# A change to a kernel

A Trainium2 kernel in Tile. Each change is traced through the code before it is run; then its result is given, and at the end why.

## The inputs

From the reference program:

~~~python
kernel_name = 'mk_gnn_resnorm_d4_gnn_r32_69cb88'
~~~

The reference program's inputs, by name, type and shape:

~~~text
x: float32 [3125, 128]
src: int32 [103125]
dst: int32 [103125]
edge_weight: float32 [103125]
L0_gnn_weight: float32 [128, 128]
L0_gnn_b: float32 [128]
L1_gnn_W: float32 [128, 128]
L1_gnn_att_src: float32 [4, 32]
L1_gnn_att_dst: float32 [4, 32]
L1_gnn_gat_bias: float32 [128]
L1_gnn_skip_W: float32 [128, 128]
L1_gnn_skip_b: float32 [128]
L1_gnn_ln_g: float32 [128]
L1_gnn_ln_b: float32 [128]
L2_gnn_Wq: float32 [128, 128]
L2_gnn_Wk: float32 [128, 128]
L2_gnn_Wv: float32 [128, 128]
L2_gnn_Wo: float32 [128, 128]
L3_gnn_w1_l: float32 [128, 256]
L3_gnn_w1_r: float32 [128, 256]
L3_gnn_b1: float32 [256]
L3_gnn_w2_l: float32 [256, 128]
L3_gnn_w2_r: float32 [256, 128]
L3_gnn_b2: float32 [128]
~~~

## The kernel

This version passes the check below. Parts that the changes do not touch are left out, as marked.

~~~python
from contextlib import ExitStack, contextmanager, nullcontext
import concourse.bass as bass
from concourse import mybir
from concourse.masks import make_identity
from concourse._compat import with_exitstack
F32 = mybir.dt.float32
BF16 = mybir.dt.bfloat16
F16 = mybir.dt.float16
F32R = mybir.dt.float32r
I32 = mybir.dt.int32
AF = mybir.ActivationFunctionType
OP = mybir.AluOpType
AX = mybir.AxisListType
PSUM = bass.MemoryType.PSUM
P = 128
N = 3125
NB = 25
NP = NB * P
# ... lines 19 to 28 left out
H, C = 4, 32
# ... lines 30 to 34 left out
):
    nc = tc.nc
    cst = ctx.enter_context(tc.tile_pool(name="cst", bufs=1))
# ... lines 38 to 41 left out
    ident = cst.tile([P, P], F32, name="ident")
    make_identity(nc, ident)
# ... lines 44 to 59 left out
    with ExitStack() as st:
# ... lines 61 to 87 left out
        nc.vector.tensor_tensor(
            away, spare[:, None, :].to_broadcast([P, KC // G, G]),
# ... lines 90 to 106 left out
        for s, a in enumerate((l1_as, l1_ad)):
            for h in range(H):
                nc.scalar.dma_start(att[h * C : (h + 1) * C, s, h : h + 1], a[h, :].rearrange("(c o) -> c o", o=1))
# ... lines 110 to 120 left out
        for s in range(KC // G):
            kr = kps.tile([P, G * P], F32, name="kr")
            wr_ps = kps.tile([P, G * P], F32, name="wr_ps")
            for q in range(G):
                c = s * G + q
                cols = slice(q * P, (q + 1) * P)
                nc.tensor.transpose(kr[:, cols], key[:, c : c + 1].to_broadcast([P, P]), ident)
                nc.tensor.transpose(wr_ps[:, cols], w_f[:, c : c + 1].to_broadcast([P, P]), ident)
# ... lines 129 to 149 left out
            for q in range(G):
# ... lines 151 to 154 left out
                for e in adds:
                    tc.declare_no_dep(d.ins, e.ins, reason="rows differ within a group")
# ... lines 157 to 165 left out
    def transposed(ps, o, i):
        for b0, n in GB:
            t = ps.tile([P, 512], F32, name="tr")
            for k in range(n):
                nc.tensor.transpose(t[:, k * P : (k + 1) * P], i[:, b0 + k, :], ident)
            copy(o[:, b0 * P : (b0 + n) * P], t[:, : n * P])
    def added_back(ps, o, i, plus):
        for b0, n in GB:
            t = ps.tile([P, 512], F32, name="tr")
            for k in range(n):
                nc.tensor.transpose(t[:, k * P : (k + 1) * P], i[:, (b0 + k) * P : (b0 + k + 1) * P], ident)
# ... lines 177 to 191 left out
    def layer_norm(o, i):
        with tc.tile_pool(name="ln", bufs=1) as lp:
# ... lines 194 to 205 left out
    with ExitStack() as st:
        fp = st.enter_context(tc.tile_pool(name="fp0", bufs=1))
        cp = st.enter_context(tc.tile_pool(name="cp0", bufs=2))
# ... lines 209 to 214 left out
        rows = table[0 : NP * NP, :].rearrange("(i p j) t -> i p (j t)", p=P, j=NP)
        for i in range(NB):
            cw = cp.tile([P, NP, 2], F32, name="cw")
            after_all(nc.sync.dma_start(cw.rearrange("p j t -> p (j t)"), rows[i]), adds)
            for k, (c, n) in enumerate(CH):
                nc.tensor.matmul(acc[:, k, :n], nm[:, i, :], cw[:, c : c + n, 1], start=(i == 0), stop=(i == NB - 1))
            cc = cp.tile([P, NP], F32, name="cc")
            nc.scalar.activation(cc, cw[:, :, 0], AF.Copy, accum_out=deg[:, i : i + 1])
# ... lines 223 to 228 left out
    with ExitStack() as st:
# ... lines 230 to 232 left out
        with tc.tile_pool(name="fp1", bufs=1) as fp, tc.tile_pool(name="ps1", bufs=4, space=PSUM) as ps:
# ... lines 234 to 241 left out
            nc.vector.tensor_tensor(r, r, both[:, None, :].to_broadcast([P, NB, P]), OP.add)
            wide = fp.tile([P, H, P], F32, name="wide")
            for h in range(H):
                nc.vector.tensor_copy(wide[:, h, :], att[:, 0, h : h + 1].to_broadcast([P, P]))
# ... lines 246 to 250 left out
        cp = st.enter_context(tc.tile_pool(name="cp1", bufs=2))
# ... lines 252 to 254 left out
        def counts(i):
            cc = cp.tile([P, NP], F32, name="cc")
            nc.sync.dma_start(cc, cd[i])
            own = cc[:, i * P : (i + 1) * P]
            nc.vector.tensor_tensor(own, own, ident, OP.add)
            no = cp.tile([P, NP], BF16, name="no")
# ... lines 261 to 263 left out
        def weights(i, h, cc, no, z):
            t = cp.tile([P, NP], F32, name="t")
# ... lines 266 to 272 left out
            e = cp.tile([P, NP], F32, name="e")
# ... lines 274 to 278 left out
        def gather(h, e, acc):
            for b0, n in GB:
                tr = ps.tile([P, 512], F32, name="tr")
                for k in range(n):
                    nc.tensor.transpose(tr[:, k * P : (k + 1) * P], e[:, (b0 + k) * P : (b0 + k + 1) * P], ident)
                eT = sp.tile([P, 512], F32, name="eT", bufs=4)
                nc.scalar.copy(eT[:, : n * P], tr[:, : n * P])
                for k in range(n):
                    b = b0 + k
                    nc.tensor.matmul(
                        acc[h * C : (h + 1) * C, :P], nm[:, b, h * C : (h + 1) * C], eT[:, k * P : (k + 1) * P],
                        start=(b == 0), stop=(b == NB - 1),
                    )
        def finish(i, z, acc):
# ... lines 293 to 295 left out
            nc.tensor.transpose(tr[:, :P], aT, ident)
            nc.vector.tensor_scalar(z, z, 1e-16, None, OP.add)
            nc.vector.reciprocal(z, z)
            for h in range(H):
                o = r[:, i, h * C : (h + 1) * C]
                nc.vector.scalar_tensor_tensor(o, tr[:, h * C : (h + 1) * C], z[:, h : h + 1], o, OP.mult, OP.add)
# ... lines 302 to 315 left out
    nc.vector.tensor_tensor(r, r, g_row[:, None, :].to_broadcast([P, NB, P]), OP.mult)
    nc.vector.tensor_tensor(r, r, b_row[:, None, :].to_broadcast([P, NB, P]), OP.add)
# ... lines 318 to 320 left out
    with ExitStack() as st:
# ... lines 322 to 324 left out
        with tc.tile_pool(name="fp2", bufs=1) as fp, tc.tile_pool(name="ps2", bufs=4, space=PSUM) as ps:
# ... lines 326 to 332 left out
        cp = st.enter_context(tc.tile_pool(name="cp2", bufs=2))
# ... lines 334 to 337 left out
        for i in range(NB):
            cc = cp.tile([P, NP], F32, name="cc")
            nc.sync.dma_start(cc, cd[i])
            no = cp.tile([P, NP], BF16, name="no")
            nc.gpsimd.tensor_scalar(no, cc, 0.0, -BIG, OP.is_equal, OP.mult)
            t = cp.tile([P, NP], F32, name="t")
# ... lines 344 to 359 left out
            ct = cp.tile([P, NB, P], F32, name="ct")
            for b0, n in GB:
                tr = ps.tile([P, 512], F32, name="tr")
                for k in range(n):
                    nc.tensor.transpose(tr[:, k * P : (k + 1) * P], cc[:, (b0 + k) * P : (b0 + k + 1) * P], ident)
                copy(ct[:, b0 : b0 + n, :].rearrange("p b d -> p (b d)"), tr[:, : n * P])
            nc.sync.dma_start(ctd[:, :, i * P : (i + 1) * P].rearrange("b p d -> p b d"), ct)
            for b0, n in GB:
                tr = ps.tile([P, 512], F32, name="tr")
                for k in range(n):
                    nc.tensor.transpose(tr[:, k * P : (k + 1) * P], t[:, (b0 + k) * P : (b0 + k + 1) * P], ident)
# ... lines 371 to 378 left out
    with ExitStack() as st:
        fp = st.enter_context(tc.tile_pool(name="fp3", bufs=1))
        cp = st.enter_context(tc.tile_pool(name="cp3", bufs=3))
# ... lines 382 to 387 left out
        for b0, n in GB:
            t = ps.tile([P, 512], F32, name="tr")
            for k in range(n):
                nc.tensor.transpose(t[:, k * P : (k + 1) * P], rdeg[:, b0 + k : b0 + k + 1].to_broadcast([P, P]), ident)
            copy(rdr[:, b0 * P : (b0 + n) * P], t[:, : n * P])
        def mean(o, i):
            acc = ap.tile([P, len(CH), 512], F32, name="acc")
            for b in range(NB):
                ct = cp.tile([P, NP], F32, name="ct")
                nc.sync.dma_start(ct, ctd[b])
                for k, (c, n) in enumerate(CH):
                    nc.tensor.matmul(acc[:, k, :n], i[:, b, :], ct[:, c : c + n], start=(b == 0), stop=(b == NB - 1))
            for k, (c, n) in enumerate(CH):
                nc.vector.tensor_tensor(o[:, c : c + n], acc[:, k, :n], rdr[:, c : c + n], OP.mult)
        xT = fp.tile([P, NP], F32, name="xT")
        transposed(ps, xT, x)
        aT = fp.tile([P, NP], F32, name="aT")
        mean(aT, x)
        uT = fp.tile([P, 2, NP], F32, name="uT")
        for f in range(2):
            for c, n in CH:
                t = ps.tile([P, 512], F32, name="tr")
                nc.tensor.matmul(t[:, :n], w1l[:, f * P : (f + 1) * P], aT[:, c : c + n], start=True, stop=False)
                nc.tensor.matmul(t[:, :n], w1r[:, f * P : (f + 1) * P], xT[:, c : c + n], start=False, stop=True)
                nc.scalar.activation(uT[:, f, c : c + n], t[:, :n], AF.Relu, bias=b1[:, f : f + 1])
        for b0, n in GB:
            t = ps.tile([P, 512], F32, name="tr")
            for k in range(n):
                for f in range(2):
                    nc.tensor.matmul(
                        t[:, k * P : (k + 1) * P], uT[:, f, (b0 + k) * P : (b0 + k + 1) * P], w2l[:, f, :],
                        start=(f == 0), stop=(f == 1),
                    )
            copy(nm[:, b0 : b0 + n, :].rearrange("p b d -> p (b d)"), t[:, : n * P])
        vT = fp.tile([P, NP], F32, name="vT")
        for c, n in CH:
            t = ps.tile([P, 512], F32, name="tr")
            for f in range(2):
                nc.tensor.matmul(t[:, :n], w2r[:, f, :], uT[:, f, c : c + n], start=(f == 0), stop=(f == 1))
            copy(vT[:, c : c + n], t[:, :n])
        mean(aT, nm)
        nc.vector.tensor_tensor(aT, aT, vT, OP.add)
        nc.scalar.activation(aT, aT, AF.Sigmoid, bias=b2)
        added_back(ps, r, aT, x)
    layer_norm(x, r)
    nc.sync.dma_start(out[0 : NF * P, :].rearrange("(b p) d -> p b d", p=P), x[:, 0:NF, :])
    nc.sync.dma_start(out[NF * P : N, :], x[0:NR, NF, :])
ER = 816
EW = 256
WN = 5
NW = 640
NG = 5
BW = 16
KW = WN * NB
NBT = NW // BW
# ... lines 443 to 449 stand in the diff
UP = 2.0**60
WS = 2.0**15
GM = 40.0
IG = [(0, 12), (12, 13)]
QG = [(0, 12), (12, 13)]
GN = 13
LN = N - (NB - 1) * P
GT = [(0, 4), (4, 4), (8, 4), (12, 4), (16, 4), (20, 2), (22, 2), (24, 1)]
NE = N + 1
CN = [(c, min(512, NE - c)) for c in range(0, NE, 512)]
CW = NE - 3 * 512
SN = [[(0, 512), (512, 512), (1024, 512)], [(0, 398), (398, 398), (796, 398), (1194, 395)]]
@with_exitstack
def fast_path(
    ctx, tc, flag, x_in, src, dst, ew, l0_w, l0_b, l1_w, l1_as, l1_ad, l1_gb, l1_sw, l1_sb, l1_g, l1_b,
    l2_wq, l2_wk, l2_wv, l2_wo, l3_w1l, l3_w1r, l3_b1, l3_w2l, l3_w2r, l3_b2, out,
):
    nc = tc.nc
    cst = ctx.enter_context(tc.tile_pool(name="f_cst", bufs=1))
    dram = ctx.enter_context(tc.tile_pool(name="f_dram", bufs=1, space=bass.MemoryType.DRAM))
    ctd = dram.tile([NB, P, NP], BF16, name="f_ctd")
    wd = dram.tile([NP, NP], F32, name="wd")
    ident = cst.tile([P, P], F32, name="f_ident")
    ident_b = cst.tile([P, P], BF16, name="ident_b")
    ones = cst.tile([P, P], F32, name="ones")
    nc.vector.memset(ones, 1.0)
    x = cst.tile([P, NB, P], F32, name="f_x")
    deg = cst.tile([P, NB], F32, name="f_deg")
    good = cst.tile([P, 5], F32, name="good")
    whole = cst.tile([P, 4], F32, name="whole")
    m_all = cst.tile([P, 1], F32, name="m_all")
    nc.vector.memset(m_all, 0.0)
    rr = [0]
    def copy(o, i):
        rr[0] ^= 1
        if rr[0]:
            nc.scalar.copy(o, i)
        else:
            nc.vector.tensor_copy(o, i)
    def load(name, ap, shape):
        t = cst.tile(shape, F32, name=name)
        with tc.issue_after(x_load.ins):
            nc.sync.dma_start(t, ap)
        return t
    def row(name, v, n):
# ... lines 495 to 507 left out
    zps = zero.enter_context(tc.tile_pool(name="f_zps", bufs=1, space=PSUM))
# ... lines 509 to 514 left out
    cps = three.enter_context(tc.tile_pool(name="f_cps", bufs=3, space=PSUM))
# ... lines 516 to 519 left out
    with ExitStack() as st:
# ... lines 521 to 533 left out
        make_identity(nc, ident)
# ... lines 535 to 548 left out
        prep.append(nc.vector.tensor_copy(diff[:, 0:1], ident[:, 0:1]))
        prep.append(nc.vector.tensor_tensor(diff[:, 1:], ident[:, 1:], ident[:, 0 : P - 1], OP.subtract))
# ... lines 551 to 554 left out
        prep.append(nc.vector.tensor_copy(ident_b, ident))
# ... lines 556 to 565 left out
        dk = zps.tile([P, RR + 1], F32, name="dk", tag="acc0")
# ... lines 567 to 573 left out
        def first_rows(g0, g1):
# ... lines 575 to 578 left out
            g = slice(g0, g1)
            nc.vector.tensor_tensor(
                less[:, g], wr[:, g, 0:RR], thr[:, g, None].to_broadcast([P, n, RR]), OP.is_lt
# ... lines 582 to 616 left out
    def keys_of(kid, kic, wei):
        k_ = ep.tile([P, 4, P], BF16, name="k_")
        w_ = ep.tile([P, 2, P], F32, name="w_", bufs=2)
        t = cps.tile([P, 4, P], F32, name="t", tag="cw")
        for h in range(2):
            nc.tensor.transpose(t[:, h, :], kid[:, h * P : (h + 1) * P], ident)
            last = nc.tensor.transpose(t[:, 2 + h, :], kic[:, h * P : (h + 1) * P], ident)
        nc.scalar.copy(k_, t)
        t = cps.tile([P, 4, P], F32, name="t", tag="cw")
        for h in range(2):
            with tc.issue_after(last.ins):
                tip["t"] = nc.tensor.transpose(t[:, h, :], wei[:, h * P : (h + 1) * P], ident)
        nc.scalar.activation(w_, t[:, 0:2, :], AF.Copy, scale=WS)
        return k_, w_
    def each(i, h):
        return i[:, h, :].rearrange("p (b w) -> p b w", w=BW)
    def pairs(i, h):
        return each(i, h)[:, :, :, None].to_broadcast([P, P // BW, BW, 2])
    def spread_keys(k_, w_):
        kd2 = kp.tile([P, P // BW, 2, BW, 2], BF16, name="kd2")
        kc2 = kp.tile([P, P // BW, 2, BW, 2], BF16, name="kc2")
        w2 = [kp.tile([P, P // BW, 2, BW, 2], F16, name=f"w2_{s}") for s in range(2)]
# ... lines 639 to 648 left out
    def second_parts(kd2, kc2, w2, wt):
        for h in range(2):
            tip["keys"] = nc.scalar.copy(w2[1][:, :, h, :, :], pairs(wt, h))
        return kd2, kc2, w2, wt
    tip = {}
    @contextmanager
    def behind(*names):
        with ExitStack() as st:
            for n in names:
                if n in tip:
                    st.enter_context(tc.issue_after(tip[n].ins))
            yield
# ... lines 661 to 676 left out
    for s, a in enumerate((l1_as, l1_ad)):
        for h in range(H):
            with tc.issue_after(x_load.ins):
                nc.sync.dma_start(att[h * C : (h + 1) * C, s * H + h : s * H + h + 1], a[h, :].rearrange("(c o) -> c o", o=1))
# ... lines 681 to 700 left out
    def products_of_weights():
        nc.gpsimd.tensor_tensor(both, gb_row, sb_row, OP.add)
        tw = {}
        for name, w in (("l1", l1_wt), ("q", wqt), ("k", wkt), ("v", wvt)):
            t = zps.tile([P, P], F32, name="trw", tag="acc3")
            nc.tensor.transpose(t, w, ident)
            tw[name] = ep.tile([P, P], F32, name="tw_" + name)
            nc.scalar.copy(tw[name], t)
        t = zps.tile([P, P], F32, name="trw", tag="acc3")
        nc.tensor.matmul(t[:, 0 : 2 * H], tw["l1"], att, start=True, stop=True)
        nc.scalar.copy(watt, t[:, 0 : 2 * H])
        t = zps.tile([P, P], F32, name="trw", tag="acc3")
        nc.tensor.matmul(t, tw["q"], tw["k"], start=True, stop=True)
        nc.scalar.copy(wyv[:, 0:P], t)
        t = zps.tile([P, P], F32, name="trw", tag="acc3")
        nc.tensor.matmul(t, tw["v"], wot, start=True, stop=True)
        nc.scalar.copy(wyv[:, P:], t)
    def xw_of(b0, n):
        t = zps.tile([P, 512], F32, name="trx", tag="acc0")
        for k in range(n):
            nc.tensor.transpose(t[:, k * P : (k + 1) * P], x[:, b0 + k, :], ident)
        xT = ep.tile([P, 512], F32, name="f_xTb")
        nc.scalar.copy(xT[:, : n * P], t[:, : n * P])
        t = zps.tile([P, 512], F32, name="trx", tag="acc2")
        for k in range(n):
            nc.tensor.matmul(t[:, k * P : (k + 1) * P], xT[:, k * P : (k + 1) * P], l0_wt, start=True, stop=True)
        nc.scalar.activation(
            xw[:, b0 : b0 + n, :].rearrange("p b d -> p (b d)"), t[:, : n * P], AF.Copy, scale=1.0 / WS
        )
    def layer_norm(lp, o, i, blocks, scalar=False):
        b0, n = blocks
        bs = lp.tile([P, n, 6], F32, name="bs")
        mv = lp.tile([P, n, 2], F32, name="mv")
        for b in range(n):
            nc.vector.bn_stats(bs[:, b, :], i[:, b0 + b, :])
        for b in range(n):
            nc.vector.bn_aggr(mv[:, b, :], bs[:, b, :])
        sd = lp.tile([P, n], F32, name="sd")
        nc.vector.tensor_scalar(sd, mv[:, :, 1], EPS, None, OP.add)
        nc.scalar.activation(sd, sd, AF.Sqrt)
        nc.vector.reciprocal(sd, sd)
        if scalar:
            ms = lp.tile([P, n], F32, name="ms")
            nc.vector.scalar_tensor_tensor(ms, mv[:, :, 0], -1.0, sd, OP.mult, OP.mult)
            for b in range(n):
                nc.scalar.activation(
                    o[:, b0 + b, :], i[:, b0 + b, :], AF.Identity, bias=ms[:, b : b + 1], scale=sd[:, b : b + 1]
                )
# ... lines 749 to 758 stand in the diff
                cw.rearrange("p c d -> p (c d)"), wd[i * P : (i + 1) * P, (b0 + h) * P : (b0 + h + m) * P]
            )
            for j in range(h, h + m):
                steps.append(lambda j=j, a=cw[:, j - h, :]: nc.tensor.matmul(
                    accs[j // 4][:, j % 4, :], a, xw[:, i, :], start=(i == 0 and j % 4 == 0),
                    stop=(i == NB - 1 and (j % 4 == 3 or j == n - 1)), skip_group_check=True,
                ))
        return steps
    def add0(*args):
        for f in adds0(*args):
            f()
    def end0(acc, b0, n):
        i = x[:, b0 : b0 + n, :]
        added = nc.vector.scalar_tensor_tensor(i, acc[:, 0:n, :], 0.0, i, OP.max, OP.add)
        layer_norm(lp0, i, i, (0, n), True)
        return added
    zp = front.enter_context(tc.tile_pool(name="f_zp", bufs=4))
    sp = front.enter_context(tc.tile_pool(name="f_stg", bufs=2))
    SB = 4
    wv_ = wd.rearrange("(w i) (c d) -> w (i c) d", i=WN, d=P)
    def make(b):
        if 1 <= b % 8 <= 4 and b < NBT - 8:
            with behind(0, "ws"):
                if b % 8 == 1:
                    keys[b // 8 + 1] = columns_of(b // 8 + 1)
                else:
                    keys[b // 8 + 1] = (keys_of, lambda *k: rests(*spread_keys(*k)), second_parts)[b % 8 - 2](*keys[b // 8 + 1])
        kd2, kc2, w2, wl = keys[b // 8]
        ohd = op_.tile([P, 2 * BW, P], F16, name="ohd")
        ohc = ohcs[b % 2]
# ... lines 789 to 797 stand in the diff
        both_ = [(ohd, kd2, P // 2), (ohc, kc2, (KW + 1) // 2)]
        for o, k, a in both_[:: 1 if b else -1]:
            for ww in some(0):
                made_ = nc.vector.tensor_tensor(
                    packed(o, ww)[:, :, 0:a], twos(k)[:, ww, 0:a],
                    ramp.rearrange("p (a t) -> p a t", t=2)[:, None, 0:a, :].to_broadcast(
                        [P, ww.stop - ww.start, a, 2]
                    ),
                    OP.is_equal,
                )
        if b == 0:
            with tc.issue_after(made_.ins):
                keys[0] = second_parts(*rests(kd2, kc2, w2, wl))
            kd2, kc2, w2, wl = keys[0]
        wod = []
        for s in range(2):
            f = of_.tile([P, 2 * BW, P], F16, name="wod")
            for ww in some(s):
                tip[s] = nc.vector.tensor_tensor(packed(f, ww), packed(ohd, ww), twos(w2[s])[:, ww], OP.mult)
# ... lines 817 to 823 stand in the diff
    ohcs = [ep.tile([P, 2 * BW, P], F16, name=f"ohc{k}") for k in range(2)]
    for o in ohcs:
        nc.gpsimd.memset(o[:, :, KW + 1 : P], 0.0)
    kept = []
    def store_counts(cs, i0, n, c=slice(0, NB)):
        nc.sync.dma_start(ctd[c, :, i0 : i0 + n].rearrange("c d i -> d c i"), cs[:, c, 0:n])
    cs = None
    acc0 = None
    done = 0
    extra = []
    todo = []
    order = None
    cur = make(0)
    for b in range(NBT):
        ohd, ohc, wod, more = cur
        cur = make(b + 1) if b + 1 < NBT else None
        nw = BW if b < NBT - 1 else LW
        if b % SB == 0:
            cs = sp.tile([P, NB, SB * BW * WN], BF16, name="cs")
            if b + SB == NBT:
                nc.gpsimd.memset(cs[:, :, ((SB - 1) * BW + LW) * WN :], 0.0)
        ws = sp.tile([P, BW, P], F32, name="ws", bufs=3)
        for k in range(0, nw, 4):
            cp = cps.tile([P, 4, P], F32, name="cp", tag="cw")
            wp = cps.tile([P, 4, P], F32, name="wp", tag="cw")
            for j in range(4):
                for q in range(2):
                    w = q * BW + k + j
                    nc.tensor.matmul(
                        cp[:, j, 0:KW], ohd[:, w, :], ohc[:, w, 0:KW], start=(j == 0 and q == 0), stop=(j == 3 and q == 1),
                        skip_group_check=True,
                    )
            for j in range(4):
                for q in range(2):
                    w = q * BW + k + j
                    for s in range(2):
                        tip["made"] = made = nc.tensor.matmul(
                            wp[:, j, :], ohc[:, w, :], wod[s][:, w, :], start=(j == 0 and q == 0 and s == 0),
                            stop=(j == 3 and q == 1 and s == 1), skip_group_check=True,
                        )
            i0 = (b % SB) * BW * WN + k * WN
            acts(
                nc.scalar.copy, cs[:, :, i0 : i0 + 4 * WN].rearrange("p c (w i) -> p c w i", i=WN),
                cp[:, :, 0:KW].rearrange("p w (i c) -> p c w i", c=NB),
            )
            if k % 8 == 4 and kept:
                store_counts(*kept.pop(0))
            more(k)
            tip["ws"] = acts(nc.scalar.copy, ws[0:KW, k : k + 4, :], wp[0:KW])
            if order:
                m = min(3, len(todo)) if b > 3 else 0
                for f in todo[:m]:
                    f()
                del todo[:m]
                if len(todo) <= 20 and (done + 1) * P <= b * BW * WN:
                    todo += adds0(zp, done, acc0, (0, Z0))
                    done += 1
        for a, e in ((0, 112), (112, KW)):
            nc.sync.dma_start(wv_[b * BW : b * BW + nw, a:e, :].rearrange("w k d -> k w d"), ws[a:e, 0:nw, :])
        if b == NBT - 1:
            for i in range(0, ZA, 3):
                held = of_.tile([P, 2 * 8, P], F32, name="wod")
                for j in range(3):
                    a = held[:, j * (NB - Z0) : (j + 1) * (NB - Z0), :]
                    nc.sync.dma_start(
                        a.rearrange("p c d -> p (c d)"), wd[(i + j) * P : (i + j + 1) * P, Z0 * P : NB * P]
                    )
                    extra += [(i + j, k, a[:, k, :]) for k in range(NB - Z0)]
        if b % SB == SB - 1 and b < NBT - 1:
            kept += [(cs, (b - SB + 1) * BW * WN, SB * BW * WN, slice(c, c + 5)) for c in range(0, NB, 5)]
        if b < 2:
            with behind("t", "keys"):
                for blocks in GB[4 * b : 4 * b + 4]:
                    xw_of(*blocks)
            if b == 1:
                nc.scalar.dma_start(xw[P - 1 : P, NB - 1, :], l0_b.rearrange("(o k) -> o k", o=1))
        if b == 2:
            with tc.issue_after(made.ins):
                products_of_weights()
            acc0 = [zps.tile([P, 4, P], F32, name=f"acc{k}", tag=f"acc{k}") for k in range(Z0 // 4)]
            order = ExitStack()
            order.enter_context(tc.manual_schedule(engines={mybir.EngineType.PE, mybir.EngineType.SP}))
    three.close()
    zpp = zero.enter_context(tc.tile_pool(name="f_zpp", bufs=1, space=PSUM))
    left = GB[Z0 // 4 :]
    acc1 = [zpp.tile([P, 4, P], F32, name=f"left{k}") for k in range(len(left))]
# ... lines 910 to 918 stand in the diff
                acc1[j // 4][:, j % 4, :], a, xw[:, i, :], start=(i == 0 and j % 4 == 0), stop=False, skip_group_check=True
            )
# ... lines 921 to 927 stand in the diff
    front.close()
    r = xw
    def turned(ps, xT, b0, n, tag="tr"):
        t = ps.tile([P, 512], F32, name="tr", tag=tag)
        for k in range(n):
            nc.tensor.transpose(t[:, k * P : (k + 1) * P], x[:, b0 + k, :], ident)
        copy(xT[:, b0 * P : (b0 + n) * P], t[:, : n * P])
    lp = ctx.enter_context(tc.tile_pool(name="f_p12", bufs=1))
    xT = lp.tile([P, NP], F32, name="f_xT")
    self_ = lp.tile([P, NB, H, C + 1], F32, name="self_")
    vo = self_.rearrange("p b h c -> p b (h c)")
    nq = lp.tile([P, NB], F32, name="nq")
    nm = lp.tile([P, len(QG)], F32, name="f_nm")
    due = []
    now = [0]
    lag = [1]
    spare = []
    ends = []
    def later(k, f):
        due.append((now[0] + k, f))
    def step():
        todo = [f for k, f in due if k <= now[0]]
        due[:] = [(k, f) for k, f in due if k > now[0]]
        for f in todo:
            f()
        now[0] += 1
    def bank():
# ... lines 955 to 961 stand in the diff
        return d
    def spread(d, n, o):
        t = bank()
        nc.tensor.matmul(t[:, 0:n], ones, d, start=True, stop=True)
        nc.vector.tensor_copy(o, t[:, 0:n])
    def most(sp, v, n, then):
        t = bank()
        nc.tensor.transpose(t[0:n, 0:P], v, ident)
        def seen():
            nc.vector.tensor_reduce(m_all[0:n, :], t[0:n, 0:P], AX.X, OP.max)
            d = sp.tile([P, 2 * H], F32, name="d_all")[:, 0:n]
            nc.vector.tensor_scalar(d, ident[:, 0:n], m_all[:, 0:1], None, OP.mult)
            later(1, lambda: widely(d))
        def widely(d):
            t = bank()
            nc.tensor.matmul(t[:, 0:n], ones, d, start=True, stop=True)
            later(lag[0], lambda: then(t[:, 0:n]))
        later(lag[0], seen)
    def moments1(sp, i, i0, n):
        bs = sp.tile([P, 13, 6], F32, name="bs1")[:, 0:n]
        mv = sp.tile([P, 13, 2], F32, name="mv1")[:, 0:n]
        for b in range(n):
            nc.vector.bn_stats(bs[:, b, :], i[:, i0 + b, :])
        for b in range(n):
            nc.vector.bn_aggr(mv[:, b, :], bs[:, b, :])
        sd = sp.tile([P, 13], F32, name="sd1")[:, 0:n]
        nc.vector.tensor_scalar(sd, mv[:, :, 1], EPS, None, OP.add)
        return mv, sd
    def norm1(sp, i, i0, n):
        mv, sd = moments1(sp, i, i0, n)
        nc.scalar.activation(sd, sd, AF.Sqrt)
        return sp, mv, sd
    def norm2(state, o, i, i0, n, on_v=False):
        sp, mv, sd = state
        nc.vector.reciprocal(sd, sd)
        if on_v:
            for b in range(n):
                nc.vector.tensor_scalar(
                    o[:, i0 + b, :], i[:, i0 + b, :], mv[:, b, 0:1], sd[:, b : b + 1], OP.subtract, OP.mult
                )
            return
        ms = sp.tile([P, 13], F32, name="ms1")[:, 0:n]
        nc.vector.scalar_tensor_tensor(ms, mv[:, :, 0], -1.0, sd, OP.mult, OP.mult)
        for b in range(n):
            nc.scalar.activation(
                o[:, i0 + b, :], i[:, i0 + b, :], AF.Identity, bias=ms[:, b : b + 1], scale=sd[:, b : b + 1]
            )
    def turn4(junk, b0, n):
        def one():
            t = bank()
            for k in range(n):
                nc.tensor.transpose(t[:, k * P : (k + 1) * P], x[:, b0 + k, :], ident)
# ... lines 1014 to 1069 left out
    def turns1(sp, i0, n, each):
        steps = []
        for b in range(0, n, 4):
            m = min(4, n - b)
            one, two = turn4(sp, i0 + b, m)
            steps.append(one)
            steps.append(lambda two=two: two(0))
            if m > 2:
                steps.append(lambda two=two: two(2))
        steps[0]()
        for k, f in enumerate(steps[1:]):
# ... lines 1081 to 1099 left out
    with ExitStack() as st:
        l1 = st.enter_context(tc.tile_pool(name="f_lp1", bufs=1))
# ... lines 1102 to 1105 left out
        fa = l1.tile([P, 2, NB, H], F32, name="fa")
# ... lines 1107 to 1112 left out
        F1 = C + 1
# ... lines 1114 to 1116 left out
        cp = st.enter_context(tc.tile_pool(name="f_cp1", bufs=8))
        mp = st.enter_context(tc.tile_pool(name="f_mp1", bufs=6))
        dp = st.enter_context(tc.tile_pool(name="f_dp1", bufs=2))
        for g in range(Z0 // 4):
            end0(acc0[g], *GB[g])
        def scores1(g):
            b0, n = GB[g]
            tag = f"acc{g if b0 < Z0 else 1}"
            turned(zps, xT, b0, n, tag)
            t, a = (t8, b0) if b0 < Z0 else (zps.tile([P, 512], F32, name="tr_s", tag="acc0"), 0)
# ... lines 1127 to 1129 left out
                    start=True, stop=True,
                )
            if b0 >= Z0:
                heads(t, b0, n)
            t = zps.tile([P, 512], F32, name="tr_ad", tag=tag)
            nc.tensor.matmul(t[0:H, : n * P], watt[:, H:], xT[:, b0 * P : (b0 + n) * P], start=True, stop=True)
            ad = fp.tile([H, 512], F32, name="ad", bufs=1)
            nc.scalar.copy(ad[:, : n * P], t[0:H, : n * P])
            nc.sync.dma_start(add_[:, b0 * P : (b0 + n) * P], ad[:, : n * P])
        def heads(t, b0, n):
            b = slice(b0, b0 + n)
            z = b0 * 2 * H if b0 < Z0 else 0
            nc.vector.tensor_copy(sa[:, b, :], t[:, z : z + n * 2 * H].rearrange("p (b h) -> p b h", h=2 * H))
            nc.vector.tensor_scalar(nas[:, b], sa[:, b, 0:H], -1.0, None, OP.mult)
            nc.gpsimd.tensor_scalar(bas[:, b], sa[:, b, 0:H], UP, None, OP.mult)
        def factors(b0, n):
            b = slice(b0, b0 + n)
            kb = km[:, None, :].to_broadcast([P, n, H])
            ta = fp.tile([P, NB, H], F32, name="ta", bufs=1)[:, 0:n]
            nc.vector.tensor_tensor(ta, sa[:, b, 0:H], kb, OP.subtract)
            u = fp.tile([P, NB, H], F32, name="u", bufs=1)[:, 0:n]
            nc.vector.tensor_tensor(u, sa[:, b, H:], kb, OP.add)
            e = fp.tile([P, 2, NB, H], F32, name="e", bufs=1)[:, :, 0:n]
            nc.vector.tensor_scalar(e[:, 0], u, 0.8, 0.0, OP.mult, OP.min)
            nc.vector.tensor_scalar(e[:, 1], u, -0.8, 0.0, OP.mult, OP.min)
            nc.scalar.activation(fa[:, 0, b], ta, AF.Exp)
            nc.scalar.activation(fa[:, 1, b], ta, AF.Exp, scale=0.2)
            nc.scalar.activation(own1[:, b], ta, AF.Exp, scale=-0.8)
            nc.scalar.activation(fb[:, :, b], e, AF.Exp)
            nc.vector.tensor_scalar(fa[:, 1, b], fa[:, 1, b], -1.0, None, OP.mult)
            nc.vector.tensor_tensor(own1[:, b], own1[:, b], fb[:, 1, b], OP.mult)
            nc.vector.tensor_tensor(own1[:, b], own1[:, b], fb[:, 0, b], OP.max)
            nc.gpsimd.tensor_tensor(self_[:, b, :, C], own1[:, b], fa[:, 0, b], OP.mult)
            split3(
                fp, lambda k: of_v(b, k).rearrange("p a (s c) -> p a s c", c=F1)[:, :, :, C],
                fa[:, :, b].rearrange("p s b h -> p (b h) s"), [P, n * H, 2], "fs", [P, 12 * H, 2],
            )
            v = vp[:, b].rearrange("p b h k c -> p (b h) k c")
            nc.vector.tensor_scalar(v[:, :, :, 2 * F1 + C], v[:, :, :, F1 + C], -1.0, None, OP.mult)
        def of_v(b, k):
            return vp[:, b].rearrange("p b h k c -> p (b h) k c")[:, :, k, 0 : 2 * F1]
        def values(b):
            n = min(2, NB - b)
            t = zps.tile([P, 2, P], F32, name="trw2", tag=f"acc{b // 2 % 2}")
            for k in range(n):
                nc.tensor.matmul(t[:, k, :], xT[:, (b + k) * P : (b + k + 1) * P], l1_wt, start=True, stop=True)
# ... lines 1176 to 1185 stand in the diff
            split3(
                fp, lambda k: of_v(b, k).rearrange("p a (s c) -> p a s c", c=F1)[:, :, :, 0:C],
                v.rearrange("p b h s c -> p (b h) s c"), [P, n * H, 2, C], "vs", [P, 2 * H, 2, C],
            )
            v = vp[:, b].rearrange("p b h k c -> p (b h) k c")
            nc.vector.tensor_scalar(v[:, :, :, 2 * F1 : 2 * F1 + C], v[:, :, :, F1 : F1 + C], -1.0, None, OP.mult)
        items = [(g, h, c) for g in range(len(IG)) for h in range(H) for c in range(NB)]
        adrs = {}
        ready_ = {}
        pins = {}
        summed = []
        def behind_sum(c):
            if summed and 2 <= c <= 5:
                return tc.issue_after(summed[-1].ins)
            return ExitStack()
        def masks(g, h, c):
            i0, n = IG[g]
            if c == 0:
                adr = dp.tile([P, GN * P], F32, name="adr")
                nc.sync.dma_start(
                    adr[:, : n * P],
                    bass.AP(tensor=add_.tensor, offset=add_.offset + h * NP + i0 * P, ap=[[0, P], [1, n * P]]),
                )
                adrs[g, h] = adr
            ct = cp.tile([P, GN * P], BF16, name="ct1")
            nc.sync.dma_start(ct[:, : n * P], ctd[c, :, i0 * P : (i0 + n) * P])
            m = mp.tile([P, GN * P], BF16, name="cm")
            if c % 5 == 4 and (h == 0 or c == 14):
                with behind_sum(c):
                    pins["v"] = nc.vector.scalar_tensor_tensor(
                        m[:, : n * P], adrs[g, h][:, : n * P], nas[:, c, h : h + 1], ct[:, : n * P], OP.is_gt, OP.mult
                    )
            else:
                pins["a"] = nc.scalar.activation(
                    m[:, : n * P], adrs[g, h][:, : n * P], AF.Relu, bias=bas[:, c, h : h + 1], scale=UP
                )
                with behind_sum(c):
                    pins["v"] = nc.vector.tensor_tensor(m[:, : n * P], m[:, : n * P], ct[:, : n * P], OP.min)
            whole = not (h > 0 and c % 5 == 1)
            if not whole:
                pins["v"] = nc.vector.tensor_tensor(ct[:, : n * P], ct[:, : n * P], m[:, : n * P], OP.subtract)
            ready_[g, h, c] = (ct, m, whole)
        spare.append(lambda: zps.tile([P, 512], F32, name="few", tag="acc1"))
        keep = {}
        def top():
            heads(t8, 0, 8)
            ex = fp.tile([P, H], F32, name="ex", bufs=1)
            nc.vector.tensor_reduce(ex, sa[:, 0:8, 0:H].rearrange("p b h -> p h b"), AX.X, OP.max)
            keep["d"] = highest(fp, ex, H)
        def more_values():
            nonlocal ready
            values(ready)
            ready += 2
        ready = 0
        marks = {ZA - 1: lambda: [scores1(g) for g in range(2)], ZA: top}
        marks[ZA + 1] = lambda: (spread(keep["d"], H, km), factors(0, 8))
        marks[ZA + 2] = lambda: (more_values(), scores1(2))
        marks[ZA + 3] = more_values
        marks[ZA + 4] = lambda: scores1(3)
        marks[ZA + 5] = more_values
# ... lines 1246 to 1256 stand in the diff
                masks(*items[(i - 19) // 2])
        sp = st.enter_context(tc.tile_pool(name="f_sp1", bufs=2))
        later(3, lambda: scores1(Z0 // 4))
        later(5, lambda: scores1(Z0 // 4 + 1))
        later(7, lambda: factors(Z0, NB - Z0))
        for g, (b0, n) in enumerate(left):
            added = end0(acc1[g], b0, n)
        def in_range():
            ex = fp.tile([P, 2 * H], F32, name="ex2", bufs=1)
            nc.vector.tensor_reduce(ex[:, 0:H], sa[:, :, 0:H].rearrange("p b h -> p h b"), AX.X, OP.max)
            nc.vector.tensor_reduce(ex[:, H:], nas.rearrange("p b h -> p h b"), AX.X, OP.max)
            def rest(t):
                ka = fp.tile([P, 2 * H], F32, name="ka", bufs=1)
                nc.vector.tensor_copy(ka, t)
                nc.vector.tensor_tensor(ka[:, 0:H], ka[:, 0:H], km, OP.subtract)
                nc.vector.tensor_scalar(ka[:, 0:H], ka[:, 0:H], 2.0, None, OP.mult)
                nc.vector.tensor_tensor(ka[:, H:], ka[:, H:], km, OP.add)
                sm = fp.tile([P, 1], F32, name="sm", bufs=1)
                nc.vector.tensor_reduce(sm, ka, AX.X, OP.max)
                nc.vector.tensor_scalar(good[:, 0:1], sm, GA, None, OP.is_le)
            later(1, lambda: most(fp, ex, 2 * H, rest))
        def products(acc, g, h, c, k):
            ct, m, whole = ready_[g, h, c]
            def out_(a, z):
                return acc[k // 2][:, k % 2 * HW : (k % 2 + 1) * HW].rearrange("p (s c) -> p s c", s=3)[:, :, a:z]
            w = PW if h == 0 else 2 * F1
            z = 2 * F1 if whole else F1
            nc.tensor.matmul(
                out_(F1, w), ct[:, k * P : (k + 1) * P], vp[:, c, h, :, 2 * F1 : F1 + w],
                start=(c == 0 and k % 2 == 0), stop=False, skip_group_check=True,
            )
            pins["p"] = nc.tensor.matmul(
                out_(0, z), m[:, k * P : (k + 1) * P], vp[:, c, h, :, 0:z],
                start=False, stop=(c == NB - 1 and (k % 2 == 1 or k == IG[g][1] - 1)), skip_group_check=True,
            )
        def skips(b, last):
            n = min(4, last - b)
            t = bank()
            for k in range(n):
                nc.tensor.matmul(
                    t[:, k * P : (k + 1) * P], xT[:, (b + k) * P : (b + k + 1) * P], l1_swt, start=True, stop=True
                )
            later(lag[0], lambda: nc.vector.tensor_tensor(
                r[:, b : b + n, :], t[:, 0 : n * P].rearrange("p (b d) -> p b d", d=P),
                both[:, None, :].to_broadcast([P, n, P]), OP.add,
# ... lines 1302 to 1304 left out
        def sums(acc, g, h):
# ... lines 1306 to 1319 left out
            fbb = [fb[:, s, i0 : i0 + n, h, None].to_broadcast([P, n, F1]) for s in range(2)]
# ... lines 1321 to 1326 left out
            def quotients():
                rz = pool.tile([P, GN], F32, name="rz")[:, 0:n]
                nc.vector.tensor_scalar(rz, hi[:, :, C], 1e-38, None, OP.max)
                nc.vector.reciprocal(rz, rz)
                nc.gpsimd.tensor_tensor(
                    hi[:, :, 0:C], hi[:, :, 0:C], rz[:, :, None].to_broadcast([P, n, C]), OP.mult
                )
                rh = r[:, i0 : i0 + n, h * C : (h + 1) * C]
                nc.gpsimd.tensor_tensor(rh, rh, hi[:, :, 0:C], OP.add)
# ... lines 1336 to 1354 left out
        for x_, (g, h, c) in enumerate(items):
            i0, n = IG[g]
            if c == 0:
                acc = [zps.tile([P, 512], F32, name="acc1", tag=f"acc{k}") for k in ((3, 4, 2), (0, 3, 4, 2))[g]]
                acc += [zpp.tile([P, 512], F32, name="acc1", tag=k) for k in ("tr_sa", "left0", "left1")]
            if (g, h, c) == (0, 1, 0):
                lag[0] = 4
            if (g, h, c) in ((0, 1, 0), (0, 3, 0)):
                later(0, lambda of=IG[h // 2]: skips(of[0], sum(of)))
            if (g, h, c) == (0, 2, 12):
                later(0, in_range)
            if x_ % 5 == 4 and 2 <= x_ // 10 <= 9:
                b = (x_ - 24) // 5 * 2
                if b < NB:
                    xs = x[:, b : min(b + 2, NB), :]
                    nc.gpsimd.tensor_tensor(xs, xs, b_row[:, None, :].to_broadcast([P, xs.shape[1], P]), OP.add)
            with ExitStack() as behind:
                if x_ >= NB:
                    for i in pins.values():
                        behind.enter_context(tc.issue_after(i.ins))
# ... lines 1375 to 1407 left out
    class Banks:
        def __init__(self, names):
            self.names, self.used = names, {}
        def tile(self, shape, d, name, tag=None):
            tag = tag or name
            of = self.names[tag]
            k = self.used[tag] = self.used.get(tag, -1) + 1
            return pool8.tile(shape, d, name=name, tag=f"bank{of[k % len(of)]}")
# ... lines 1416 to 1450 left out
    with ExitStack() as st:
        l2 = st.enter_context(tc.tile_pool(name="f_lp2", bufs=1))
        yT = l2.tile([P, NP], F32, name="yT")
        cp = st.enter_context(tc.tile_pool(name="f_cp2", bufs=3))
# ... lines 1455 to 1462 left out
        def degrees():
# ... lines 1464 to 1467 left out
            nc.tensor.transpose(t[0:NB, 0:P], rdeg, ident)
# ... lines 1469 to 1501 left out
        def scores(q, c):
            i0, n = QG[q]
            w = min(n * P, N - i0 * P)
            ct = cp.tile([P, 13 * P], BF16, name="ct2")
            nc.sync.dma_start(ct[:, :w], ctd[c, :, i0 * P : i0 * P + w])
            e = cp.tile([P, 13 * P], F32, name="e2")
# ... lines 1508 to 1545 left out
        for x_, (q, c) in enumerate(items):
# ... lines 1547 to 1572 left out
            elif c == NB - 1:
# ... lines 1574 to 1578 left out
                for k0 in range(0, n, 3):
                    m = min(3, n - k0)
                    t = acc[k0 // 3][:, 0 : m * (P + 1)].rearrange("p (b d) -> p b d", d=P + 1)
                    z = cp.tile([P, 3], F32, name="z2")
# ... lines 1583 to 1598 left out
    with ExitStack() as st:
# ... lines 1600 to 1610 left out
        def add1(ct, b, k):
            for s in range(2):
                done = nc.tensor.matmul(
# ... lines 1614 to 1616 left out
            return done
        for b in range(NB - HB):
            for h in range(2):
                ct = early[b, h] if b < 2 else widened(*loaded(half3(b, h)))
                for k in ((0, 1, 2), (3, 4, 5, 6))[h]:
                    a = CN[k][0] - h * CN[3][0]
                    done = add1(ct[:, a : a + CN[k][1]], b, k)
            if 3 <= b < 17 and b % 2:
                with tc.issue_after(done.ins):
# ... lines 1626 to 1692 left out
        def turned_back(c, n):
# ... lines 1694 to 1696 left out
            for j in range(m):
                w = min(P, n - j * P)
                nc.tensor.transpose(t[0:w, j, :], sg[c][:, j * P : j * P + w], ident)
# ... lines 1700 to 1741 left out
        def finish3(banks, on_v=False):
            b0 = banks[0][1] // P
            m = sum((n + P - 1) // P for _, _, n in banks)
# ... lines 1745 to 1772 left out
        after = iter(())
# ... lines 1774 to 1779 left out
        after = finish3(first)
# ... lines 1781 to 1789 left out
        after = finish3(then, True)
# ... lines 1791 to 1844 left out
def kernel(**inputs):
# ... lines 1846 to 1851 left out
    for name in _INS:
        a = _np.ascontiguousarray(inputs[name])
        arrays[f"in_{name}_dram"] = a
        args.append(nc.dram_tensor(f"in_{name}_dram", a.shape, mybir.dt.from_np(a.dtype), kind="ExternalInput").ap())
    for i, (shape, dtype) in enumerate(_OUTS):
        dt = mybir.dt.from_np(_np.dtype(dtype))
        args.append(nc.dram_tensor(f"out_{i}_dram", shape, dt, kind="ExternalOutput").ap())
# ... lines 1859 to 1862 left out
~~~

## The check

Each version is built for the chip and then run in the instruction-level simulator with its race detector on. The run must end, and the outputs must be finite and agree with the reference within bounds. A version can fail by a data race, a semaphore race, a deadlock, NaN or inf, wrong values, a read of memory that it has not written, or a refusal by the build. The simulator fills memory that was never written with NaN and refuses most reads of bytes that still belong to an earlier tile. Tile gives a tile its slot at its first write; tiles of one tag take their slots in the order in which the code first writes them, while other ready work may be reordered; a deadlock over slots is found when the kernel is built.

## Change 1, to the kernel above

~~~diff
--- before.py
+++ after.py
@@ -443,7 +443,7 @@
 LW = 4
 AW = 10
 NL = (NBT - 1) * BW + LW
-ZA = 6
+ZA = 3
 Z0 = 20
 V1 = 100
 GA = 80.0
@@ -749,10 +749,10 @@
             return
         for b in range(n):
             nc.vector.tensor_scalar(o[:, b0 + b, :], i[:, b0 + b, :], mv[:, b, 0:1], sd[:, b : b + 1], OP.subtract, OP.mult)
-    def adds0(pool, i, accs, blocks, tag="cw"):
+    def adds0(pool, i, accs, blocks, tag="cw", of=(0, 10)):
         b0, n = blocks
         steps = []
-        for h in range(0, n, 10):
+        for h in [h for h in of if h < n]:
             m = min(10, n - h)
             cw = pool.tile([P, min(10, n), P], F32, name="cw", tag=tag)[:, 0:m]
             nc.sync.dma_start(
@@ -789,9 +789,10 @@
         def twos(k):
             k = k[:, b % 8, :, :, :].rearrange("p q w t -> p (q w) t")
             return k[:, :, None, :].to_broadcast([P, 2 * BW, P // 2, 2])
+        aw = AW if b > 2 else AW + 2
         def some(s):
             if b < NBT - 1:
-                return [slice(0, 2 * BW if s == 0 else 2 * BW - AW)]
+                return [slice(0, 2 * BW if s == 0 else 2 * BW - aw)]
             return [slice(0, LW), slice(BW, BW + LW)]
         def packed(o, ww):
             return o[:, ww].rearrange("p w (a t) -> p w a t", t=2)
@@ -817,7 +818,8 @@
             wod.append(f)
         def more(k):
             if b < NBT - 1:
-                for w in range(BW - AW + (0, 4, 7, AW)[k // 4], BW - AW + (4, 7, AW, AW)[k // 4]):
+                ends_ = (0, aw // 2 - 1, 3 * aw // 4, aw, aw)
+                for w in range(BW - aw + ends_[k // 4], BW - aw + ends_[k // 4 + 1]):
                     at = (b % 8) * BW + w
                     acts(nc.scalar.activation, wod[1][:, BW + w, :], ohd[:, BW + w, :], AF.Copy, scale=wl[:, 1, at : at + 1])
         return ohd, ohc, wod, more
@@ -910,9 +912,12 @@
     t8 = zpp.tile([P, 512], F32, name="tr_sa")
     for f in todo:
         f()
-    rows = [adds0(zp, i, acc0, (0, Z0)) for i in range(done, NB)]
-    for f in sum(rows[:-2], []):
+    for f in sum([adds0(zp, i, acc0, (0, Z0)) for i in range(done, NB - 2)], []):
         f()
+    rows = [[], []]
+    for h in (0, 10):
+        for k in range(2):
+            rows[k] += adds0(zp, NB - 2 + k, acc0, (0, Z0), of=(h,))
     def adds1(some):
         for i, j, a in some:
             nc.tensor.matmul(
@@ -921,7 +926,7 @@
     adds1(extra)
     store_counts(cs, (NBT - SB) * BW * WN, SB * BW * WN)
     for k in range(0, Z0, 4):
-        for steps in rows[-2:]:
+        for steps in rows:
             for f in steps[k : k + 4]:
                 f()
     order.close()
@@ -955,7 +960,7 @@
         return spare[-1]()
     def highest(sp, v, n):
         t = bank()
-        nc.tensor.transpose(t[0:n, 0:P], v, ident)
+        tip["few"] = nc.tensor.transpose(t[0:n, 0:P], v, ident)
         nc.vector.tensor_reduce(m_all[0:n, :], t[0:n, 0:P], AX.X, OP.max)
         d = sp.tile([P, 2 * H], F32, name="d_all")[:, 0:n]
         nc.vector.tensor_scalar(d, ident[:, 0:n], m_all[:, 0:1], None, OP.mult)
@@ -1176,10 +1181,11 @@
             h_ = t[:, 0:n].rearrange("p b (h c) -> p b h c", c=C)
             b = slice(b, b + n)
             v = fp.tile([P, 2, H, 2, C], F32, name="v")[:, 0:n]
-            for s in range(2):
-                nc.vector.tensor_tensor(
-                    v[:, :, :, s, :], h_, fa[:, s, b, :, None].to_broadcast([P, n, H, C]), OP.mult
-                )
+            nc.vector.tensor_tensor(
+                v.rearrange("p b h s c -> p (b h) s c"),
+                h_.rearrange("p b h c -> p (b h) c")[:, :, None, :].to_broadcast([P, n * H, 2, C]),
+                fa[:, :, b].rearrange("p s b h -> p (b h) s")[:, :, :, None].to_broadcast([P, n * H, 2, C]), OP.mult,
+            )
             nc.gpsimd.tensor_tensor(
                 self_[:, b, :, 0:C], v[:, :, :, 0, :], own1[:, b, :, None].to_broadcast([P, n, H, C]), OP.mult,
             )
@@ -1246,11 +1252,12 @@
         marks[ZA + 6] = lambda: scores1(4)
         marks[ZA + 7] = lambda: (more_values(), heads(t8, 8, Z0 - 8))
         marks[ZA + 8] = lambda: factors(8, Z0 - 8)
-        for i in (15, 17, 20, 22):
+        for i in (12, 14, 16, 18, 20, 22):
             marks[i] = more_values
         for i in range(NB):
             if i >= ZA:
-                add0(cp, i, acc1, (Z0, NB - Z0), "ct1")
+                with behind(*("few",)[: i > ZA + 1]):
+                    add0(cp, i, acc1, (Z0, NB - Z0), "ct1")
             if i in marks:
                 marks[i]()
             if i in (19, 21, 23):
~~~

### Trace

1. Hunks in order.
 - `ZA` 6 to 3: the `held` loop over tag "wod", the `extra` list, the `marks` keys, and the `i >= ZA` rows into `acc1` (banks left0/left1).
 - `adds0` takes `of=(0, 10)`: zp tag "cw", cp tag "ct1".
 - `aw` is 12 for b ≤ 2: the split of `wod[1]` between VectorE and `more`.
 - `more` has new boundaries `ends_`.
 - Rows 23 and 24 are built by half rows, through tag "cw".
 - The final interleave reads `rows`.
 - `highest` records `tip["few"]`.
 - `values` makes `v` in one `tensor_tensor`, with PSUM tags acc0/acc1.
 - `marks` gets 12, 14, 16, 18, 20, 22, and `add0` sits in `behind("few")` for i > ZA + 1.

2. `ZA`. `for i in range(0, ZA, 3)` now runs once, i = 0. Its three slices of NB - Z0 = 5 blocks fill 15 of 16 blocks of `held`. `held` is 16·128·4 = 8192 bytes and the normal wod tile is 32·128·2 = 8192, so the slot is unchanged. `extra` holds rows 0, 1, 2 with five blocks each. `adds1(extra)` starts each bank at row 0, j % 4 == 0. The later loop begins at i = 3 and ends at 24. Are rows 3 to 5, formerly from `held`, still added? Yes: `if i >= ZA: ... add0(cp, i, acc1, ...)` takes them, each once, and the stop flag falls at row 24.

3. `adds0`. For n = 20 the list is [0, 10]; for n = 5 it is [0]. Both equal the old range. For `of=(10,)`, m = 10, the DMA reads from column (0+10)·P, and j runs 10 to 19 with `a = cw[:, j - h]`. Parameters `i`, `n` and `accs` are bound per call, so the lambdas do not mix rows 23 and 24.

4. Row accounting. The new code always adds rows 23 and 24, so is `done` ever 24 at that point? Three steps are popped per quarter from b = 4 on. Through b = 38 that is 35·12 = 420, and b = 39 has nw = LW = 4, one quarter, so 423. Row d is queued only when 20d minus the popped count is at most 20. Row 22 needs 420 popped: reached at the last quarter of b = 38, with 23·128 = 2944 ≤ 3040. Row 23 needs 440, never reached. So `done` is 23, `range(23, 23)` is empty, and nothing is added twice or skipped.

5. Slots of "cw", bufs=4. The new allocation order is 23/0, 24/0, 23/10, 24/10. The remaining `todo` matmuls come before these DMAs, so the four earlier tiles are released by work that is earlier in PE order. The interleave `for k in range(0, Z0, 4)` then uses all four tiles, and exactly four slots exist. Does SP order block? The four DMAs need only slots freed by `todo` and the already traced stores to `wd`; `store_counts` comes behind them. No cycle. `rows[0]` has 20 steps with j = 0..19 in order, because h = 0 is appended before h = 10, so the slices [k : k+4] address one bank each.

6. `aw`. For b = 0, VectorE writes windows 0 to 19 of `wod[1]`. `ends_` is (0, 5, 9, 12, 12), so `more` writes 16+w for w = 4..8, then 9..12, then 13..15, then none: 20 to 31 are covered. Is each written before its matmul? Group k = 0 reads w 0..3 of half 1, from VectorE. Group 4 reads 4..7, from `more(0)`. Group 8 reads 8..11: 8 from `more(0)`, the rest from `more(4)`. Group 12 reads 12 from `more(4)` and 13..15 from `more(8)`. `more(k)` is traced after group k and before group k+4. For b = 3 onward, aw = 10 gives (0, 4, 7, 10, 10), the old numbers. `more` closes over its own b and `aw`.

7. Scale value at b = 0: `wl` is rebound by `kd2, kc2, w2, wl = keys[0]` before `more` runs. Index `at` = w within half 1 matches `wl[:, 1, at]`. The two methods give the same product on a one-hot column.

8. `tip["few"]`. `("few",)[: i > ZA + 1]` is empty up to i = 4 and has the name from i = 5. `highest` runs in `top` at i = 3, so the key exists. `behind` is rebound by `with ExitStack() as behind` only in the item loop, which comes later; here it is still the context manager. The edge binds the PE matmuls of rows 5 to 24 after the transpose. That transpose needs `ex` from `heads(t8, 0, 8)`, hence `scores1` 0 and 1 at i = 2, and the acc1 bank freed by the copy out in `scores1(1)`. None of these needs row 5 or a ct1 slot, so no cycle arises.

9. `marks`. 2: scores1(0), scores1(1); 3: top; 4: spread, factors(0, 8); 5: values(0), scores1(2); 6: values(2); 7: scores1(3); 8: values(4); 9: scores1(4); 10: values(6), heads(t8, 8, 12); 11: factors(8, 12). Then 12..22 by twos give values(8), (10), (12), (14), (16), (18). Values 0..7 follow factors(0, 8); values 8..19 follow factors(8, 12), which ends at block 19, and `xT` up to 19 is written at i = 9. No key collides. Masks start at i = 19, needing `add_` blocks 0..11 and `bas`, both ready.

10. After the loop `ready` is 20, formerly 16. The next call is values(20), which needs `fa` of block 20, written by `later(7, lambda: factors(Z0, NB - Z0))`. Could a later call come before step 7? The caller is in left-out lines. Printed lines show only that vp[20] is wanted at item 20. This remains an open risk, not a finding.

11. `values`. `v` is [P, n, 4, 2, 32]; b stride 256, h stride 64, so (b h) merges. `h_` has b stride 128 and h stride 32, merging with a zero-step s. `fa[:, :, b]` gives (b h) of unit step with s stride NB·H, the view already used in `factors`. The shapes are all [P, n·4, 2, 32], three free dims, within the three 3-D patterns the Trainium skill gives for this instruction under "DVE: scalar operands". Only `h_` is in PSUM, so the limit of one PSUM tensor input holds; the output is SBUF fp32. The result is v[.., s, :] = h·fa[s], as before. For n = 1 the same strides hold.

12. PSUM banks: values alternates acc0 and acc1, "few" uses acc1. acc0's tiles 0 and 1 were read by `end0` before. The zpp banks left0/left1 hold the open groups and no mark writes them.

13. Weighing: no fault is established by the printed lines. The riskiest new access is values(16) and values(18) moved into the loop, closed by `marks[ZA + 8] = lambda: factors(8, Z0 - 8)` at i = 11. The residual danger is an unwritten read at block 20 through an unseen caller. The forecast is that the version should pass.

Verdict before the run: it passes the check (chance of passing: 81 in 100).

### Result

The version passed the check.

## Why change 1 passed

A near version read memory that it had not written, or went out of bounds:

~~~text
RuntimeError: Attempt to read data for sbuf tensor wod_336 (id: 84) accessed memory that's uninitialized
~~~

From that version to this one:

~~~diff
--- before.py
+++ after.py
@@ -790,5 +790,5 @@
             k = k[:, b % 8, :, :, :].rearrange("p q w t -> p (q w) t")
             return k[:, :, None, :].to_broadcast([P, 2 * BW, P // 2, 2])
-        aw = AW if b > 2 else AW + 4
+        aw = AW if b > 2 else AW + 2
         def some(s):
             if b < NBT - 1:
~~~

The tightest place is the hand-over of `wod[1]` between VectorE and `more`. For b ≤ 2, `aw = AW if b > 2 else AW + 2` gives 12. VectorE then writes windows 0 to 19 through `slice(0, 2 * BW if s == 0 else 2 * BW - aw)`.

The first group, k = 0, reads windows 16 to 19 of `wod[1]` at q = 1, and `more(0)` is traced only after that group. So every window up to 19 must already be written. The value 12 meets this exactly. `ends_` = (0, 5, 9, 12, 12) then fills 20 to 24, 25 to 28 and 29 to 31, each before the group that reads it.

The near version had `AW + 4`, so aw was 14. VectorE stopped at window 17, and `ends_` = (0, 6, 10, 14, 14) left 18 and 19 to `more(0)`, after the k = 0 matmuls that read them. The message names tensor `wod_336` as uninitialized. It names no window or instruction, so windows 18 and 19 at b = 0 are the likely bytes.

The deciding rule is from the code and the check: aw may not exceed BW - 4 = 12, because a group of four is read before `more(k)` is traced.

The trace in hindsight. Step 6 decided it: it matched VectorE's 0 to 19 and the three `more` ranges against each group's reads, and these are the lines in which the near version failed. Step 13 ranked values(16) and values(18) as riskier, although the `aw` limit had no window to spare. The pass settles step 10's doubt about block 20 in the simulator; that step rested on left-out lines. It also shows that the `behind("few")` edge of step 8 and the four "cw" slots of step 5 build without deadlock. Behaviour on a chip: not run.

To carry over. When a change moves part of a tile's writes to a helper called after each group of matmuls, check that the first writer covers every window the first group reads, and that after each helper call the writes so far together cover the next group.
